# Neighbour maximum over a graph, then three graph attention layers

A Trainium2 kernel in raw Bass, and a series of changes to it. Each change is traced through the code, then its result is given.

`neighbour_max` walks 64 row tiles of the adjacency matrix: the PE transposes the mask into `stage` through two PSUM buffers, counts the neighbours of each 128-column segment into `cnt`, and sums bf16 splits of the features into `sums`. The vector engine takes the eight largest keys of each segment in `extract`, reads the counts, and reduces the candidates to one maximum in `finish`, while a flag starts an exact fallback loop if neighbours were missed. `first_norm` adds the input and collects statistics, and `attention_layer` then runs three times on `X`, streaming the transposed mask from `mask_t`. Engines are ordered by explicit semaphores; the `Tally` class keeps a register with the number of increments of its semaphore that a wait must reach. Each `Phase` ends with a barrier over all engines and frees its semaphores.

## The inputs

The reference program's inputs, by name, type and shape:

~~~text
x: float32 [8192, 128]
adj: int32 [8192, 8192]
L1_gnn_W: float32 [128, 128]
L1_gnn_a: float32 [256, 1]
L2_gnn_W: float32 [128, 128]
L2_gnn_a: float32 [256, 1]
L3_gnn_W: float32 [128, 128]
L3_gnn_a: float32 [256]
~~~

## The kernel

This version passes the check below. Parts that the changes do not touch are left out, as marked.

~~~python
from contextlib import ExitStack
import concourse.bass as bass
from concourse import mybir
F32 = mybir.dt.float32
BF16 = mybir.dt.bfloat16
FP8 = mybir.dt.float8e4
I32 = mybir.dt.int32
U32 = mybir.dt.uint32
U8 = mybir.dt.uint8
ALU = mybir.AluOpType
ACT = mybir.ActivationFunctionType
AXX = mybir.AxisListType.X
P = 128
N = 8192
F = 128
T = N // P
HALF = N // 2
SEG = 128
NSEG = N // SEG
SLOTS = 40
GROUPS = 4
PER = SLOTS // GROUPS
CI = 512
NC = N // CI
TC = CI // P
TRB = 8
HT = HALF // P // TRB
BIG = 3.0e38
EPS = 1e-5
THR = 1e-4
QJ = T // 4
WR = 4
def hold(eng, sem, value):
    eng.wait_ge(sem, value)
    if not isinstance(value, int):
        eng.sem_inc(SPARE[0], 1)
SPARE = []
SEMS = []
class Phase:
    def __init__(self, nc):
        self.nc, self.all = nc, []
    def __enter__(self):
        SEMS[:] = [self.take]
        return self
    def take(self, name):
        self.all.append(self.nc.alloc_semaphore(name=name))
        return self.all[-1]
    def __exit__(self, *_):
        self.nc.all_engine_barrier()
        self.nc.clear_and_free_semaphores(self.all)
        self.nc.all_engine_barrier()
class Steps:
    def __init__(self, eng, sem, base=0):
        self.eng, self.sem, self.base, self.n = eng, sem, base, 0
    def did(self, ins):
        self.n += 1
        ins.then_inc(self.sem, 1)
    def settle(self):
        self.eng.wait_ge(self.sem, self.base + self.n)
    def do(self, ins):
        self.did(ins)
        self.settle()
class Tally:
    def __init__(self, eng, sem, start=0):
        self.eng, self.sem, self.n = eng, sem, 0
        self.reg = eng.alloc_register(f"tally_{sem.name}")
        eng.reg_mov(self.reg, start)
    def wait(self, n=1):
        self.eng.reg_add(self.reg, self.reg, n)
        hold(self.eng, self.sem, self.reg)
    def did(self, ins):
        self.n += 1
        ins.then_inc(self.sem, 1)
    def settle(self):
        n, self.n = self.n, 0
        self.wait(n)
    def do(self, ins):
        self.did(ins)
        self.settle()
def neighbour_max(nc, x, adj, mask_t, x_ext, nm, deg, consts):
    ident_b, iota_b, segbase = consts
    with ExitStack() as ctx:
        sb = lambda n, s, d: ctx.enter_context(nc.sbuf_tensor(n, s, d))
# ... lines 84 to 86 left out
        localb = sb("localb", [P, HALF], BF16)
        stage = sb("stage", [P, T, CI], FP8)
        ring = sb("ring", [P, GROUPS, PER * F], F32)
        xs = sb("xs", [P, 3, T, F], BF16)
        top = sb("top", [P, NSEG, 8], BF16)
        keys = sb("keys", [P, NSEG, 8], F32)
        srt = sb("srt", [P, SLOTS], F32)
        pad = sb("pad", [P, SLOTS], F32)
        junk = sb("junk", [P, T], F32)
        idx = sb("idx", [P, 2, SLOTS], U32)
        part = sb("part", [P, GROUPS + NSEG // 8, F], F32)
        pen = sb("pen", [P, 2, T], BF16)
        pen_t = sb("pen_t", [T, 2, P], BF16)
        counts = sb("counts", [P, T], F32)
        several = sb("several", [P, T], F32)
        found = sb("found", [P, T], F32)
        due = sb("due", [P, T], F32)
        missed = sb("missed", [P, 1], F32)
        missed_all = sb("missed_all", [P, 1], F32)
        flag = sb("flag", [P, 1], I32)
        ones = sb("ones", [P, 1], BF16)
        tp = [ctx.enter_context(nc.psum_tensor(f"tp{i}", [P, TRB, P], BF16)) for i in range(2)]
        cnt = ctx.enter_context(nc.psum_tensor("cnt", [P, T], F32))
        pen_ps = ctx.enter_context(nc.psum_tensor("pen_ps", [T, P], BF16))
        sums = [ctx.enter_context(nc.psum_tensor(f"sums{i}", [P, 8, F], F32)) for i in range(2)]
        x_in = sem("x_in")
        x_copied = sem("x_copied")
        split = sem("split")
        low_ready = sem("low_ready")
        low_in = sem("low_in")
        adj_in = [sem("adj_in0"), sem("adj_in1")]
        mask_ready = sem("mask_ready")
        local_made = sem("local_made")
        transposed = sem("transposed")
        evacuated = sem("evacuated")
        stage_out = sem("stage_out")
        counted = sem("counted")
        cnt_used = sem("cnt_used")
        pen_ready = sem("pen_ready")
        pen_turned = sem("pen_turned")
        pen_in = sem("pen_in")
        sums_ready = sem("sums_ready")
        sums_used = sem("sums_used")
        dve_step = sem("dve_step")
        idx_ready = sem("idx_ready")
        gathered = [sem(f"gathered{g}") for g in range(GROUPS)]
        ring_used = sem("ring_used")
# ... lines 134 to 140 left out
        nm_done = sem("nm_done")
        block = ctx.enter_context(nc.Block())
        lim = xs[:, :, :, :].rearrange("p k t f -> p (k t f)").bitcast(F32)[:, 0:N]
        FJ = 64
        xb = stage[:, :, :].rearrange("p a b -> p (a b)").bitcast(F32)
        tmp = adjb[:, :, :].rearrange("p h n -> p (h n)").bitcast(F32)
        @block.sync
        def _(sp):
# ... lines 149 to 151 left out
            with sp.Fori(1, T) as t:
                for h in range(2):
                    hold(sp, mask_ready, t * 2 - 1 + h)
                    sp.dma_start(adjb[:, h, :], adj[bass.ds(t * P, P), h * HALF:(h + 1) * HALF]).then_inc(adj_in[h], 16)
            sp.wait_ge(flag_ready, 1)
            more = sp.value_load(flag[0:1, 0:1], min_val=0, max_val=1)
            with sp.If(more != 0):
                with sp.Fori(0, T) as t:
                    hold(sp, fb_adj_used, t + 1)
                    sp.dma_start(adjb[:, :, :].rearrange("p h n -> p (h n)"), adj[bass.ds(t * P, P), :]).then_inc(fb_adj, 16)
                    with sp.Fori(0, N // FJ) as s:
                        hold(sp, fb_step, (t * (N // FJ) + s) * 3 + 1)
# ... lines 164 to 167 left out
        def _(pool):
# ... lines 169 to 183 left out
            pool.wait_ge(missed_ready, 1)
            nc.gpsimd.partition_all_reduce(missed_all[:, :], missed[:, :], P, bass.bass_isa.ReduceOp.max).then_inc(missed_shared, 1)
        @block.scalar
        def _(act):
            act.sem_inc(evacuated, 2)
            act.sem_inc(stage_out, 16)
            def turn_in(t, k):
                hold(act, pen_turned, t + 1)
                nc.scalar.activation(pen_t[:, k % 2, :], pen_ps[:, :], ACT.Copy).then_inc(pen_in, 1)
            def stages(it, first):
                for k in range(TC):
# ... lines 195 to 202 left out
                    for b in range(2 * HT):
                        hold(act, transposed, t * 8 + 8 + b + 1)
                        nc.scalar.activation(stage[:, b * TRB:(b + 1) * TRB, k * P:(k + 1) * P],
                                             tp[b % 2][:, :, :], ACT.Copy, saturate=False).then_inc(evacuated, 1)
                    if k or not first:
                        turn_in(t - 1, k - 1)
                hold(act, evacuated, 2 + (it + 1) * 8 * TC)
                act.dma_start(mask_t[bass.ds(it, 1), :, :].rearrange("c p n -> p (c n)"),
                              stage[:, :, :].rearrange("p a b -> p (a b)").bitcast(U8)).then_inc(stage_out, 16)
            stages(0, True)
            with act.Fori(1, T // TC) as it:
                stages(it, False)
            turn_in(T - 1, T - 1)
            act.wait_ge(stage_out, (NC + 1) * 16)
        @block.tensor
        def _(pe):
            pe.sem_inc(transposed, 8)
            pe.wait_ge(split, 5)
            def sum_groups(t, k):
                hold(pe, pen_ready, t + 1)
                nc.tensor.transpose(pen_ps[:, :], pen[:, k % 2, :], ident_b[:, :]).then_inc(pen_turned, 1)
                pe.wait_ge(pen_in, t + 1)
                for e in range(NSEG // 8):
                    pe.wait_ge(sums_used, t * (NSEG // 8) + e + 1)
                    for half in range(2):
                        g0 = 8 * e + 4 * half
                        nc.tensor.matmul(sums[e % 2][:, 4 * half:4 * half + 4, :].rearrange("p g f -> p (g f)"), pen_t[:, k % 2, :],
                                         ident_b[0:T, g0:g0 + 4].unsqueeze(2).to_broadcast([T, 4, F]), start=True, stop=False, skip_group_check=True)
                        for g in range(4):
                            for part_ in range(3):
                                last = nc.tensor.matmul(sums[e % 2][:, 4 * half + g, :], stage[:, g0 + g, k * P:(k + 1) * P], xs[:, part_, g0 + g, :],
                                                        start=False, stop=(part_ == 2), skip_group_check=True)
                    last.then_inc(sums_ready, 1)
            def tiles(it, first):
                for k in range(TC):
                    t = it * TC + k
                    for h in range(2):
                        pe.wait_ge(mask_ready, t * 2 + h + 1)
                        for b in range(HT):
                            pe.wait_ge(evacuated, t * 8 + h * HT + b + 1)
                            for i in range(TRB):
                                j = (b * TRB + i) * P
                                last = nc.tensor.transpose(tp[(h * HT + b) % 2][:, i, :], maskb[:, h, j:j + P], ident_b[:, :])
                            last.then_inc(transposed, 1)
                    hold(pe, evacuated, t * 8 + 8 + 2)
                    hold(pe, cnt_used, t + 1)
                    for g in range(T):
                        last = nc.tensor.matmul(cnt[:, g:g + 1], stage[:, g, k * P:(k + 1) * P], ones[:, :], start=True, stop=True)
                    last.then_inc(counted, 1)
                    if k or not first:
                        sum_groups(t - 1, (k - 1) % TC)
            tiles(0, True)
            with pe.Fori(1, T // TC) as it:
                tiles(it, False)
            sum_groups(T - 1, TC - 1)
        @block.vector
        def _(dve):
            dve.sem_inc(local_made, 2)
            dve.sem_inc(ring_used, GROUPS)
            dve.sem_inc(sums_used, 2)
            dve.sem_inc(cnt_used, 1)
            steps = Tally(dve, dve_step)
            nc.vector.memset(part[0:1, 0, :], -BIG).then_inc(low_ready, 1)
            steps.do(nc.vector.memset(ones[:, :], 1.0))
            dve.wait_ge(x_in, 16)
            for k in range(3):
                nc.vector.tensor_copy(xs[:, k, :, :], nm[:, :, :]).then_inc(split, 1)
                dve.wait_ge(split, 2 * k + 1)
                if k < 2:
                    nc.vector.tensor_tensor(out=nm[:, :, :], in0=nm[:, :, :], in1=xs[:, k, :, :], op=ALU.subtract).then_inc(split, 1)
                    dve.wait_ge(split, 2 * k + 2)
            dve.wait_ge(low_in, 16)
            def extract(t, k):
                for h in range(2):
                    hold(dve, mask_ready, t * 2 + h + 1)
                    nc.vector.tensor_tensor(
                        out=localb[:, :].rearrange("p (s c) -> p s c", c=SEG),
                        in0=maskb[:, h, :].rearrange("p (s c) -> p s c", c=SEG),
                        in1=iota_b[:, :].unsqueeze(1).to_broadcast([P, NSEG // 2, SEG]),
                        op=ALU.mult).then_inc(local_made, 1)
                    hold(dve, local_made, t * 2 + h + 3)
                    for s in range(NSEG // 2):
                        last = nc.vector.max(out=top[:, h * (NSEG // 2) + s, :], in_=localb[:, s * SEG:(s + 1) * SEG])
                    steps.do(last)
                hold(dve, counted, t + 1)
                nc.vector.tensor_copy(counts[:, :], cnt[:, :]).then_inc(cnt_used, 1)
                hold(dve, cnt_used, t + 2)
                c = counts[:, :]
                nc.vector.tensor_scalar(pen[:, k % 2, :], c, 1.0, -BIG, ALU.not_equal, ALU.mult).then_inc(pen_ready, 1)
                steps.did(nc.vector.tensor_scalar(several[:, :], c, 2.0, None, ALU.is_ge))
                steps.did(nc.vector.tensor_reduce(deg[:, bass.ds(t, 1)], c, axis=AXX, op=ALU.add))
                steps.settle()
                steps.did(nc.vector.tensor_tensor(out=junk[:, :], in0=several[:, :], in1=c, op=ALU.mult))
                steps.do(nc.vector.scalar_tensor_tensor(out=keys[:, :, :], in0=top[:, :, :], scalar=0.0, in1=segbase[:, :, :], op0=ALU.is_gt, op1=ALU.mult))
                steps.did(nc.vector.tensor_reduce(due[:, bass.ds(t, 1)], junk[:, :], axis=AXX, op=ALU.add))
                steps.do(nc.vector.tensor_tensor(out=keys[:, :, :], in0=keys[:, :, :], in1=top[:, :, :], op=ALU.add))
                steps.do(nc.vector.tensor_tensor(out=keys[:, :, :], in0=keys[:, :, :], in1=several[:, :].unsqueeze(2).to_broadcast([P, NSEG, 8]), op=ALU.mult))
                for r in range(SLOTS // 8):
                    steps.do(nc.vector.max(out=srt[:, 8 * r:8 * r + 8], in_=keys[:, :, :]))
                    if r + 1 < SLOTS // 8:
                        steps.do(nc.vector.match_replace(out=keys[:, :, :], in_to_replace=srt[:, 8 * r:8 * r + 8], in_values=keys[:, :, :], imm_value=0.0))
                steps.do(nc.vector.tensor_scalar(pad[:, :], srt[:, :], 0.0, float(N + 1), ALU.is_equal, ALU.mult))
                steps.do(nc.vector.scalar_tensor_tensor(out=idx[:, k % 2, :], in0=srt[:, :], scalar=-1.0, in1=pad[:, :], op0=ALU.add, op1=ALU.add))
                dve.sem_inc(idx_ready, 1)
                steps.do(nc.vector.tensor_scalar(pad[:, :], srt[:, :], 0.0, None, ALU.is_gt))
                steps.do(nc.vector.tensor_reduce(found[:, bass.ds(t, 1)], pad[:, :], axis=AXX, op=ALU.add))
            def finish(t):
                for e in range(NSEG // 8):
                    hold(dve, sums_ready, t * (NSEG // 8) + e + 1)
                    nc.vector.tensor_reduce(part[:, GROUPS + e, :], sums[e % 2][:, :, :].rearrange("p g f -> p f g"), axis=AXX,
                                            op=ALU.max).then_inc(sums_used, 1)
                for g in range(GROUPS):
                    hold(dve, gathered[g], (t + 1) * 16 * PER)
                    nc.vector.tensor_reduce(part[:, g, :], ring[:, g, :].rearrange("p (k f) -> p f k", f=F), axis=AXX,
                                            op=ALU.max).then_inc(ring_used, 1)
                hold(dve, ring_used, (t + 2) * GROUPS)
                hold(dve, sums_used, (t + 1) * (NSEG // 8) + 2)
                steps.do(nc.vector.tensor_reduce(nm[:, bass.ds(t, 1), :].rearrange("p o f -> p (o f)"), part[:, :, :].rearrange("p g f -> p f g"),
                                                 axis=AXX, op=ALU.max))
            extract(0, 0)
            with dve.Fori(0, T // 2 - 1) as it:
# ... lines 324 to 328 left out
            finish(T - 1)
            steps.do(nc.vector.tensor_tensor(out=due[:, :], in0=due[:, :], in1=found[:, :], op=ALU.not_equal))
            nc.vector.tensor_reduce(missed[:, :], due[:, :], axis=AXX, op=ALU.max).then_inc(missed_ready, 1)
            dve.wait_ge(missed_shared, 1)
            nc.vector.tensor_copy(flag[:, :], missed_all[:, :]).then_inc(flag_ready, 1)
# ... lines 334 to 336 left out
            with dve.If(more != 0):
# ... lines 338 to 340 left out
                with dve.Fori(0, T) as t:
                    hold(dve, fb_adj, (t + 1) * 16)
                    nc.vector.tensor_scalar(lim, adjb[:, :, :].rearrange("p h n -> p (h n)"), 0.0, 2.0, ALU.not_equal, ALU.mult).then_inc(nm_done, 1)
                    hold(dve, nm_done, t * 3 + 1)
                    nc.vector.tensor_scalar(lim, lim, -1.0, BIG, ALU.add, ALU.mult).then_inc(nm_done, 1)
                    nc.vector.memset(part[:, 0, :], -BIG).then_inc(nm_done, 1)
                    hold(dve, nm_done, t * 3 + 3)
                    with dve.Fori(0, chunks) as s:
                        n = (t * chunks + s) * 3 + 1
                        hold(dve, fb_x, (t * chunks + s + 1) * 16)
                        nc.vector.tensor_tensor(
                            out=tmp.rearrange("p (j f) -> p j f", f=F), in0=xb.rearrange("p (j f) -> p j f", f=F),
                            in1=lim[:, bass.ds(s * FJ, FJ)].unsqueeze(2).to_broadcast([P, FJ, F]), op=ALU.min).then_inc(fb_step, 1)
                        hold(dve, fb_step, n + 1)
                        nc.vector.tensor_reduce(part[:, 1, :], tmp.rearrange("p (j f) -> p f j", f=F), axis=AXX, op=ALU.max).then_inc(fb_step, 1)
                        hold(dve, fb_step, n + 2)
                        nc.vector.tensor_tensor(out=part[:, 0, :], in0=part[:, 0, :], in1=part[:, 1, :], op=ALU.max).then_inc(fb_step, 1)
                        hold(dve, fb_step, n + 3)
                    nc.vector.tensor_copy(nm[:, bass.ds(t, 1), :].rearrange("p o f -> p (o f)"), part[:, 0, :]).then_inc(fb_adj_used, 1)
                    hold(dve, fb_adj_used, t + 2)
def first_norm(nc, x, X, deg, has, stats):
    with ExitStack() as ctx:
        sem = SEMS[0]
        bn = ctx.enter_context(nc.sbuf_tensor("bn0", [P, T, 6], F32))
        xin = ctx.enter_context(nc.sbuf_tensor("xin", [P, T, F], F32))
        x_in, step, bn_done, ag_done = sem("x_again"), sem("step0"), sem("bn_done"), sem("ag_done")
        block = ctx.enter_context(nc.Block())
        @block.sync
        def _(sp):
            sp.dma_start(xin[:, :, :], x.rearrange("(t p) f -> p t f", p=P)).then_inc(x_in, 16)
        @block.vector
        def _(dve):
            s = Steps(dve, step)
            s.do(nc.vector.tensor_scalar(has[:, :], deg[:, :], 1.0, None, ALU.min))
            s.do(nc.vector.tensor_tensor(out=X[:, :, :], in0=X[:, :, :], in1=has[:, :].unsqueeze(2).to_broadcast([P, T, F]), op=ALU.mult))
            dve.wait_ge(x_in, 16)
            s.do(nc.vector.tensor_tensor(out=X[:, :, :], in0=X[:, :, :], in1=xin[:, :, :], op=ALU.add))
            for t in range(T):
                nc.vector.bn_stats(bn[:, t, :], X[:, t, :]).then_inc(bn_done, 1)
            dve.wait_ge(bn_done, T)
            for t in range(T):
                nc.vector.bn_aggr(stats[:, t, :], bn[:, t, :]).then_inc(ag_done, 1)
            dve.wait_ge(ag_done, T)
def normalise(nc, dve, act_sqrt, sqrt_done, s, X, stats, rstd):
    s.do(nc.vector.tensor_scalar(rstd[:, :], stats[:, :, 1], EPS, None, ALU.add))
    dve.sem_inc(act_sqrt, 1)
    s.do(nc.vector.tensor_tensor(out=X[:, :, :], in0=X[:, :, :], in1=stats[:, :, 0].unsqueeze(2).to_broadcast([P, T, F]), op=ALU.subtract))
    dve.wait_ge(sqrt_done, 1)
    s.do(nc.vector.reciprocal(rstd[:, :], rstd[:, :]))
    s.do(nc.vector.tensor_tensor(out=X[:, :, :], in0=X[:, :, :], in1=rstd[:, :].unsqueeze(2).to_broadcast([P, T, F]), op=ALU.mult))
def attention_layer(nc, layer, W, a_src, a_dst, mask_t, X, has, stats, rstd, ident, lastrow, nhd, dest):
    cut = layer == 1
    with ExitStack() as ctx:
        sb = lambda n, s, d: ctx.enter_context(nc.sbuf_tensor(f"{n}_{layer}", s, d))
        names = [0]
        def sem(n):
            names[0] += 1
            return SEMS[0](f"{n}_{layer}")
        XT = sb("XT", [P, N], F32)
        GX = sb("GX", [P, T, F], F32)
        Wn = sb("Wn", [P, F], F32)
        WT = sb("WT", [P, F], F32)
        Wa = sb("Wa", [P, F + 1], F32)
        A3 = sb("A3", [P, 3], F32)
        U3 = sb("U3", [P, 3], F32)
        Urep = sb("Urep", [P, P], F32)
        sdh = sb("sdh", [P, T, 3], F32)
        dm = sb("dm", [P, 1], F32)
        D = sb("D", [P, 1], F32)
        nb = sb("nb", [P, 3], F32)
        E = sb("E", [P, T], F32)
        G = sb("G", [P, T], F32)
        zc = sb("zc", [P, 1], F32)
        mrow = sb("mrow", [1, F + 1], F32)
        cm = sb("cm", [P, P], F32)
        bn = sb("bn", [P, TC, 6], F32)
        mv = sb("mv", [P, TC, 2], F32)
        banks = [ctx.enter_context(nc.psum_tensor(f"bank{i}_{layer}", [P, 512], F32)) for i in range(8)]
        with ExitStack() as pctx:
            psem = lambda n: SEMS[0](f"{n}_{layer}")
            if cut:
                B = pctx.enter_context(nc.sbuf_tensor("B_1", [P, T], F32))
                rest = pctx.enter_context(nc.sbuf_tensor("rest_1", [P, T], F32))
            w_in, act_sqrt, sqrt_done, step = psem("w_in"), psem("act_sqrt"), psem("sqrt_done"), psem("prep_step")
# ... lines 425 to 428 left out
            mean_sb, mean_ps = psem("mean_sb"), psem("mean_ps")
            block = pctx.enter_context(nc.Block())
            NG = T // 4
            @block.sync
            def _(sp):
                sp.dma_start(Wn[:, :], W).then_inc(w_in, 16)
                sp.dma_start(A3[:, 0:1], a_src).then_inc(w_in, 16)
                sp.dma_start(A3[:, 1:2], a_dst).then_inc(w_in, 16)
            @block.gpsimd
            def _(pool):
                pool.wait_ge(dm_sb, 1)
                nc.gpsimd.partition_all_reduce(D[:, :], dm[:, :], P, bass.bass_isa.ReduceOp.max).then_inc(d_all, 1)
            @block.tensor
            def _(pe):
                pe.wait_ge(w_in, 48)
                nc.tensor.transpose(banks[4][:, 0:P], Wn[:, :], ident[:, :]).then_inc(wt_ps, 1)
                pe.wait_ge(wt_sb, 2)
                nc.tensor.matmul(banks[5][:, 0:3], WT[:, :], A3[:, :], start=True, stop=True).then_inc(u_ps, 1)
                if not cut:
                    pe.wait_ge(cm_sb, 1)
                    nc.tensor.matmul(banks[7][:, 0:F], cm[:, :], Wn[:, :], start=True, stop=True).then_inc(wa_ps, 1)
                pe.wait_ge(x_ready, 1)
                for g in range(NG):
                    if g >= 4:
                        pe.wait_ge(ev, g - 3)
                    for k in range(4):
                        last = nc.tensor.transpose(banks[g % 4][:, k * P:(k + 1) * P], X[:, 4 * g + k, :], ident[:, :])
                    last.then_inc(tr, 1)
                pe.wait_ge(u_sb, 2)
                pe.wait_ge(ev, NG)
                for t in range(T):
                    last = nc.tensor.matmul(banks[6][:, 3 * t:3 * t + 3], XT[:, t * P:(t + 1) * P], U3[:, :], start=True, stop=True)
                last.then_inc(sd_ps, 1)
                if not cut:
                    pe.wait_ge(mean_sb, 1)
                    nc.tensor.matmul(banks[4][0:1, 0:F], zc[:, :], Wn[:, :], start=True, stop=True).then_inc(mean_ps, 1)
            @block.scalar
            def _(act):
                act.wait_ge(act_sqrt, 1)
                nc.scalar.activation(rstd[:, :], rstd[:, :], ACT.Sqrt).then_inc(sqrt_done, 1)
                for g in range(NG):
                    act.wait_ge(tr, g + 1)
                    nc.scalar.activation(XT[:, g * CI:(g + 1) * CI], banks[g % 4][:, :], ACT.Copy).then_inc(ev, 1)
                act.wait_ge(nb_sb, 1)
                nc.scalar.activation(E[:, :], sdh[:, :, 1], ACT.Exp, bias=nb[:, 0:1], scale=0.8).then_inc(egb, 1)
                nc.scalar.activation(G[:, :], sdh[:, :, 1], ACT.Exp, bias=nb[:, 1:2], scale=0.2).then_inc(egb, 1)
                if cut:
                    nc.scalar.activation(B[:, :], sdh[:, :, 1], ACT.Exp, bias=nb[:, 2:3]).then_inc(egb, 1)
            @block.vector
            def _(dve):
# ... lines 479 to 496 left out
                s.do(nc.vector.tensor_copy(sdh[:, :, :].rearrange("p t c -> p (t c)"), banks[6][:, 0:3 * T]))
                nc.vector.tensor_reduce(dm[:, :], sdh[:, :, 1], axis=AXX, op=ALU.max).then_inc(dm_sb, 1)
                dve.wait_ge(d_all, 1)
                for k, r in enumerate((-0.8, -0.2, -1.0)):
# ... lines 501 to 503 left out
                if not cut:
                    s.do(nc.vector.tensor_reduce(zc[:, :], XT[:, :], axis=AXX, op=ALU.add))
                    s.do(nc.vector.tensor_scalar(zc[:, :], zc[:, :], 1.0 / N, None, ALU.mult))
                    dve.sem_inc(mean_sb, 1)
                dve.wait_ge(egb, 3 if cut else 2)
                if cut:
                    v = sdh[:, :, 2]
# ... lines 511 to 559 left out
        PO = CI // 2
        made = [0]
        def chunks(eng, chunk, end, say_last=False):
            chunk(0, 0, True)
            with eng.Fori(0, NC // 2 - 1) as it:
                chunk(it * 2 + 1, 1, False)
                chunk(it * 2 + 2, 0, False)
            if say_last:
                chunk(NC - 1, 1, False, True)
            else:
                chunk(NC - 1, 1, False)
            end(NC - 1, 1)
        @block.sync
        def _(sp):
            def load(c, b, k):
                src = mask_t[bass.ds(c, 1), :, :].rearrange("c p (t n) -> p (c t) n", n=CI)
                sp.dma_start(m[:, b, k * QJ:(k + 1) * QJ, :].bitcast(U8), src[:, k * QJ:(k + 1) * QJ, :]).then_inc(mask_in[b][k], 16)
            for b in range(2):
                for k in range(4):
                    load(b, b, k)
            with sp.Fori(0, NC // 2 - 1) as it:
                for b in range(2):
                    for k in range(4):
                        hold(sp, w_made, (it * 2 + b) * T + (k + 1) * QJ)
                        load(it * 2 + b + 2, b, k)
        if not cut:
            @block.gpsimd
            def _(pool):
                def load(c, b):
                    pool.dma_start(nhc[0:1, b, :], nhd[:, bass.ds(c * CI, CI)]).then_inc(nh_in[b], 16)
                for b in range(2):
                    load(b, b)
                with pool.Fori(0, NC // 2 - 1) as it:
                    for b in range(2):
                        hold(pool, post_ps, it * 2 + b + 1)
                        load(it * 2 + b + 2, b)
        @block.tensor
        def _(pe):
            def row_terms(c):
                if cut:
                    pe.wait_ge(rep_used, c + 1)
                nc.tensor.matmul(banks[7][:, :], Urep[:, :], XT[:, bass.ds(c * CI, CI)], start=True, stop=True).then_inc(z_ps, 1)
            def post(c, b):
                if not cut:
# ... lines 604 to 606 left out
                for k in range(TC):
# ... lines 608 to 612 left out
                    else:
                        nc.tensor.matmul(out[:, o:o + F + 1], lhs, Wa[:, :], start=True, stop=False)
                        last = nc.tensor.matmul(out[:, o:o + F + 1], nhc[0:1, b, k * P:(k + 1) * P], mrow[0:1, :], start=False, stop=True)
                last.then_inc(post_ps, 1)
            def chunk(c, b, first, last_chunk=False):
                if first:
                    row_terms(0)
                if cut:
                    for j in range(T):
# ... lines 622 to 624 left out
                        nc.tensor.matmul(banks[4][0:8, :], dest["kg"][:, j, :], u[:, j % 4, :], start=(j == 0), stop=False)
                        nc.tensor.matmul(banks[4][0:8, :], dest["km"][:, j, :], m[:, b, j, :], start=False, stop=(j == T - 1)).then_inc(g_used, 1)
                    pe.wait_ge(den_sb, c + 1)
                    pe.wait_ge(z_made, c + 1)
                    for k in range(3):
                        last = nc.tensor.matmul(banks[5 + k][:, :], dest["sel"][0:8, k, :], den7[:, :], start=True, stop=True)
                    last.then_inc(rep_ps, 1)
                for j in range(T):
                    if j == 8 and not first and not cut:
# ... lines 634 to 637 left out
                    last = nc.tensor.matmul(acc[b][:, :], GX[:, j, :], w[:, j % WR, :], start=(j == 0), stop=(j == T - 1))
                    last.then_inc(w_used, 1)
            w_in_order = Tally(pe, w_made)
            g_in_order = Tally(pe, g_made) if cut else None
# ... lines 642 to 644 left out
            def take(c, b):
                hold(act, w_used, WR + (c + 1) * T)
                hold(act, num_used, c + 1)
                if not cut:
                    nc.scalar.activation(num[:, :], acc[b][:, :], ACT.Copy).then_inc(num_ready, 1)
            def expo(c):
                hold(act, mn_done, c + 1)
                nc.scalar.activation(ex[:, :, :], ex[:, :, :], ACT.Exp).then_inc(ex_done, 1)
# ... lines 653 to 670 left out
            def end(c, b):
                if not cut:
                    take(c, b)
                expo(c)
            chunks(act, chunk, end)
        @block.vector
        def _(dve):
# ... lines 678 to 688 left out
            def scale_sums(c, b):
                hold(dve, w_used, WR + (c + 1) * T)
                s = post_steps
                s.do(nc.vector.tensor_tensor(out=num[:, :], in0=acc[b][:, :], in1=ratio[:, :], op=ALU.mult))
                s.did(nc.vector.tensor_tensor(out=num[:, :], in0=num[:, :], in1=XT[:, bass.ds(c * CI, CI)], op=ALU.add))
                s.settle()
                dve.sem_inc(num_ready, 1)
            def post(c, b):
# ... lines 697 to 712 left out
                dve.sem_inc(post_used, 1)
                nc.vector.tensor_scalar(ex[:, :, :], hp[:, :, :], 0.0, None, ALU.min).then_inc(mn_done, 1)
                hold(dve, ex_done, c + 1)
                s.do(nc.vector.scalar_tensor_tensor(out=hp[:, :, :], in0=hp[:, :, :], scalar=0.0, in1=ex[:, :, :], op0=ALU.max, op1=ALU.add))
# ... lines 717 to 725 left out
            def chunk(c, b, first):
# ... lines 727 to 752 left out
                    def keep(j):
                        nc.vector.scalar_tensor_tensor(out=u[:, j % 4, :], in0=theta[:, :], scalar=E[:, j:j + 1], in1=m[:, b, j, :],
                                                       op0=ALU.is_le, op1=ALU.mult).then_inc(u_made, 1)
# ... lines 756 to 772 left out
                hold(dve, w_made, (c + 1) * T)
                dve.sem_inc(q_used, 1)
            def wait_of(c, b):
                return (c - b + 2) * 8
            def end(c, b):
                if cut:
                    scale_sums(c, b)
                post(c, b)
            chunks(dve, chunk, end)
def program(nc, x, adj, W1, a1, W2, a2, W3, a3, out):
    mask_t = nc.dram_tensor("mask_t", [NC, P, T * CI], U8, kind="Internal").ap()
    x_ext = nc.dram_tensor("x_ext", [N + 1, F], F32, kind="Internal").ap()
    nhd = nc.dram_tensor("nhd", [1, N], F32, kind="Internal").ap()
    with ExitStack() as ctx:
        SPARE[:] = [ctx.enter_context(nc.semaphore("spare"))]
        sb = lambda n, s, d: ctx.enter_context(nc.sbuf_tensor(n, s, d))
        X = sb("X", [P, T, F], F32)
        ident = sb("ident", [P, P], F32)
        lastrow = sb("lastrow", [P, P], F32)
        deg = sb("deg", [P, T], F32)
        has = sb("has", [P, T], F32)
        nohas = sb("nohas", [P, T], F32)
        nhT = sb("nhT", [T, P], F32)
        stats = sb("stats", [P, T, 2], F32)
        rstd = sb("rstd", [P, T], F32)
        sel = sb("sel", [8, 3, P], F32)
        with Phase(nc), ExitStack() as c0:
            sb0 = lambda n, s, d: c0.enter_context(nc.sbuf_tensor(n, s, d))
            ident_b = sb0("ident_b", [P, P], BF16)
            iota_b = sb0("iota_b", [P, SEG], BF16)
            segbase = sb0("segbase", [P, NSEG, 8], F32)
            with ExitStack() as c1:
                iota_i = c1.enter_context(nc.sbuf_tensor("iota_i", [P, NSEG * 8], I32))
                made, used, again = (SEMS[0](n) for n in ("made", "used", "again"))
                block = c1.enter_context(nc.Block())
                @block.gpsimd
                def _(pool):
# ... lines 810 to 816 left out
                    s.do(nc.gpsimd.iota(iota_i[:, :], pattern=[[SEG, NSEG], [0, 8]], base=0, channel_multiplier=0))
                    s.do(nc.gpsimd.memset(sel[:, :, :], 1.0))
                    for k in range(3):
                        s.do(nc.gpsimd.affine_select(out=sel[:, k, :], in_=sel[:, k, :], compare_op=ALU.is_ge, fill=0.0, base=-3 * k, pattern=[[0, P]], channel_multiplier=1))
                        hi = (2, 5, 6)[k]
                        s.do(nc.gpsimd.affine_select(out=sel[:, k, :], in_=sel[:, k, :], compare_op=ALU.is_ge, fill=0.0, base=hi, pattern=[[0, P]], channel_multiplier=-1))
                @block.vector
                def _(dve):
                    dve.wait_ge(made, 5)
                    nc.vector.tensor_copy(ident_b[:, :], ident[:, :]).then_inc(used, 1)
                    nc.vector.tensor_copy(iota_b[:, :], iota_i[:, 0:SEG]).then_inc(used, 1)
                    dve.wait_ge(made, 6)
                    nc.vector.tensor_copy(segbase[:, :, :].rearrange("p s e -> p (s e)"), iota_i[:, :]).then_inc(again, 1)
                    dve.wait_ge(again, 1)
            neighbour_max(nc, x, adj, mask_t, x_ext, X, deg, (ident_b, iota_b, segbase))
            first_norm(nc, x, X, deg, has, stats)
        with Phase(nc), ExitStack() as c2:
            tps = c2.enter_context(nc.psum_tensor("tps", [T, P], F32))
            a, b, c, d = (SEMS[0](n) for n in ("nh_a", "nh_b", "nh_c", "nh_d"))
            block = c2.enter_context(nc.Block())
            @block.vector
            def _(dve):
                nc.vector.tensor_scalar(nohas[:, :], has[:, :], -1.0, 1.0, ALU.mult, ALU.add).then_inc(a, 1)
                dve.wait_ge(b, 1)
                nc.vector.tensor_copy(nhT[:, :], tps[:, :]).then_inc(c, 1)
            @block.tensor
            def _(pe):
                pe.wait_ge(a, 1)
                nc.tensor.transpose(tps[:, :], nohas[:, :], ident[:, :]).then_inc(b, 1)
            @block.sync
            def _(sp):
                sp.wait_ge(c, 1)
                sp.dma_start(nhd.rearrange("o (t p) -> (o t) p", p=P), nhT[:, :]).then_inc(d, 16)
                sp.wait_ge(d, 16)
        kg = sb("kg", [P, T, 8], BF16)
        km = sb("km", [P, T, 8], BF16)
        dest = {"kg": kg, "km": km, "sel": sel}
        with Phase(nc):
            attention_layer(nc, 1, W1, a1[0:F, :], a1[F:2 * F, :], mask_t, X, has, stats, rstd, ident, lastrow, nhd, dest)
        with Phase(nc):
            attention_layer(nc, 2, W2, a2[0:F, :], a2[F:2 * F, :], mask_t, X, has, stats, rstd, ident, lastrow, nhd, dest)
        with Phase(nc):
            attention_layer(nc, 3, W3, a3[F:2 * F, :], a3[0:F, :], mask_t, X, has, stats, rstd, ident, lastrow, nhd, dest)
        with Phase(nc), ExitStack() as c3:
            step, want, got, done, ready = (SEMS[0](n) for n in ("fstep", "want", "got", "written", "ready"))
            block = c3.enter_context(nc.Block())
            @block.vector
            def _(dve):
                normalise(nc, dve, want, got, Steps(dve, step), X, stats, rstd)
                dve.sem_inc(ready, 1)
            @block.scalar
            def _(act):
                act.wait_ge(want, 1)
                nc.scalar.activation(rstd[:, :], rstd[:, :], ACT.Sqrt).then_inc(got, 1)
            @block.sync
            def _(sp):
                sp.wait_ge(ready, 1)
                sp.dma_start(out.rearrange("(t p) f -> p t f", p=P), X[:, :, :]).then_inc(done, 16)
                sp.wait_ge(done, 16)
_INS = ["x", "adj", "L1_gnn_W", "L1_gnn_a", "L2_gnn_W", "L2_gnn_a", "L3_gnn_W", "L3_gnn_a"]
def kernel(**inputs):
# ... lines 878 to 882 left out
    for name in _INS:
# ... lines 884 to 887 left out
        args.append(nc.dram_tensor(f"in_{name}", a.shape, mybir.dt.from_np(a.dtype), kind="ExternalInput").ap())
    out = nc.dram_tensor("out", (N, F), F32, kind="ExternalOutput").ap()
# ... lines 890 to 893 left out
~~~

## The check

Each version is built for the chip and then run in the instruction-level simulator with its race detector on. The run must end, and the outputs must be finite and agree with the reference within bounds. A version can fail by a data race (a PSUM bank conflict among them), a semaphore race, a deadlock, NaN or inf, wrong values, a read of memory that it has not written, or a refusal by the build. The simulator fills memory that was never written with NaN and refuses most reads of bytes that still belong to an earlier tile.

## Change 1, to the kernel above

~~~diff
--- before.py
+++ after.py
@@ -97,7 +97,6 @@
         part = sb("part", [P, GROUPS + NSEG // 8, F], F32)
         pen = sb("pen", [P, 2, T], BF16)
         pen_t = sb("pen_t", [T, 2, P], BF16)
-        counts = sb("counts", [P, T], F32)
         several = sb("several", [P, T], F32)
         found = sb("found", [P, T], F32)
         due = sb("due", [P, T], F32)
@@ -106,7 +105,7 @@
         flag = sb("flag", [P, 1], I32)
         ones = sb("ones", [P, 1], BF16)
         tp = [ctx.enter_context(nc.psum_tensor(f"tp{i}", [P, TRB, P], BF16)) for i in range(2)]
-        cnt = ctx.enter_context(nc.psum_tensor("cnt", [P, T], F32))
+        cnt = ctx.enter_context(nc.psum_tensor("cnt", [P, 2, T], F32))
         pen_ps = ctx.enter_context(nc.psum_tensor("pen_ps", [T, P], BF16))
         sums = [ctx.enter_context(nc.psum_tensor(f"sums{i}", [P, 8, F], F32)) for i in range(2)]
         x_in = sem("x_in")
@@ -121,7 +120,6 @@
         evacuated = sem("evacuated")
         stage_out = sem("stage_out")
         counted = sem("counted")
-        cnt_used = sem("cnt_used")
         pen_ready = sem("pen_ready")
         pen_turned = sem("pen_turned")
         pen_in = sem("pen_in")
@@ -219,7 +217,7 @@
             pe.sem_inc(transposed, 8)
             pe.wait_ge(split, 5)
             def sum_groups(t, k):
-                hold(pe, pen_ready, t + 1)
+                pe.wait_ge(pen_ready, t + 1)
                 nc.tensor.transpose(pen_ps[:, :], pen[:, k % 2, :], ident_b[:, :]).then_inc(pen_turned, 1)
                 pe.wait_ge(pen_in, t + 1)
                 for e in range(NSEG // 8):
@@ -244,10 +242,9 @@
                                 j = (b * TRB + i) * P
                                 last = nc.tensor.transpose(tp[(h * HT + b) % 2][:, i, :], maskb[:, h, j:j + P], ident_b[:, :])
                             last.then_inc(transposed, 1)
-                    hold(pe, evacuated, t * 8 + 8 + 2)
-                    hold(pe, cnt_used, t + 1)
+                    pe.wait_ge(evacuated, t * 8 + 8 + 2)
                     for g in range(T):
-                        last = nc.tensor.matmul(cnt[:, g:g + 1], stage[:, g, k * P:(k + 1) * P], ones[:, :], start=True, stop=True)
+                        last = nc.tensor.matmul(cnt[:, k % 2, g:g + 1], stage[:, g, k * P:(k + 1) * P], ones[:, :], start=True, stop=True)
                     last.then_inc(counted, 1)
                     if k or not first:
                         sum_groups(t - 1, (k - 1) % TC)
@@ -260,10 +257,9 @@
             dve.sem_inc(local_made, 2)
             dve.sem_inc(ring_used, GROUPS)
             dve.sem_inc(sums_used, 2)
-            dve.sem_inc(cnt_used, 1)
             steps = Tally(dve, dve_step)
             nc.vector.memset(part[0:1, 0, :], -BIG).then_inc(low_ready, 1)
-            steps.do(nc.vector.memset(ones[:, :], 1.0))
+            steps.did(nc.vector.memset(ones[:, :], 1.0))
             dve.wait_ge(x_in, 16)
             for k in range(3):
                 nc.vector.tensor_copy(xs[:, k, :, :], nm[:, :, :]).then_inc(split, 1)
@@ -283,11 +279,9 @@
                     hold(dve, local_made, t * 2 + h + 3)
                     for s in range(NSEG // 2):
                         last = nc.vector.max(out=top[:, h * (NSEG // 2) + s, :], in_=localb[:, s * SEG:(s + 1) * SEG])
-                    steps.do(last)
+                steps.did(last)
                 hold(dve, counted, t + 1)
-                nc.vector.tensor_copy(counts[:, :], cnt[:, :]).then_inc(cnt_used, 1)
-                hold(dve, cnt_used, t + 2)
-                c = counts[:, :]
+                c = cnt[:, k % 2, :]
                 nc.vector.tensor_scalar(pen[:, k % 2, :], c, 1.0, -BIG, ALU.not_equal, ALU.mult).then_inc(pen_ready, 1)
                 steps.did(nc.vector.tensor_scalar(several[:, :], c, 2.0, None, ALU.is_ge))
                 steps.did(nc.vector.tensor_reduce(deg[:, bass.ds(t, 1)], c, axis=AXX, op=ALU.add))
@@ -305,7 +299,7 @@
                 steps.do(nc.vector.scalar_tensor_tensor(out=idx[:, k % 2, :], in0=srt[:, :], scalar=-1.0, in1=pad[:, :], op0=ALU.add, op1=ALU.add))
                 dve.sem_inc(idx_ready, 1)
                 steps.do(nc.vector.tensor_scalar(pad[:, :], srt[:, :], 0.0, None, ALU.is_gt))
-                steps.do(nc.vector.tensor_reduce(found[:, bass.ds(t, 1)], pad[:, :], axis=AXX, op=ALU.add))
+                steps.did(nc.vector.tensor_reduce(found[:, bass.ds(t, 1)], pad[:, :], axis=AXX, op=ALU.add))
             def finish(t):
                 for e in range(NSEG // 8):
                     hold(dve, sums_ready, t * (NSEG // 8) + e + 1)
~~~

The change gives `cnt` two halves that the vector engine reads directly, removes `counts` and `cnt_used`, replaces two PE `hold` calls with plain waits, and drops or defers several `steps` settles. Two things are to be checked: whether the remaining PE waits keep each `cnt` half intact until its reads end, and whether the deferred `steps` increments keep `localb` safe and match the settles in every `dve.Fori` iteration.

For tile t the PE writes one half of `cnt`; four DVE ops in `extract` read it (into `pen`, `several`, `deg` and `junk`), and tile t + 2 writes it again. In between the PE issues `sum_groups` for t, which at e = 7 waits for `sums_used` at 8t + 8. The preload gives 2 and earlier `finish` calls 8t, so six come from `finish(t)`. Those reduces need `sums_ready` above 8t, hence `pen_ready` at t + 1 from `extract` of t. `finish(t)` therefore stands behind that `extract` and its settles, and the half is not rewritten before its reads end.

In `extract(0, 0)`, h = 0, a `tensor_tensor` fills all 4096 columns of `localb`, and 32 `nc.vector.max` ops read them. `steps.did(last)` now follows the h loop, so none of the 32 increments any semaphore, and no wait ahead of the next write to `localb` covers them. At h = 1 the next `tensor_tensor` waits only for `mask_ready` at 2 and overwrites `localb`: a data race. It precedes `dve.Fori`, so the pending `found` count is not reached.

Verdict: it fails with a data race.

Result: the version failed with a data race.

~~~text
RaceCondition: Single-core race (core 0)
WRITE(localb) without proper synchronization with prior op READ(localb) which is DVE instruction #12, but this WRITE is only synchronized with DVE instructions through #11.
Prior Instruction I-3952 : DVE Max wait:S[local_made]>=3 out=[dt.bfloat16@top_set:[[512, 128], [1, 8]]] in=[dt.bfloat16@localb_set:[[4096, 128], [1, 128]]] 
Current Instruction I-3985 : DVE TensorTensor wait:S[mask_ready]>=2 out=[dt.bfloat16@localb_set:[[4096, 128], [1, 4096]]] in=[dt.bfloat16@maskb_set+4096:[[8192, 128], [1, 4096]], dt.bfloat16@iota_b_set:[[128, 128], [0, 32], [1, 128]]] op=AluOpType.mult  update:S[local_made]++1
~~~

## Change 2, to the kernel above

~~~diff
--- before.py
+++ after.py
@@ -263,7 +263,7 @@
             dve.sem_inc(cnt_used, 1)
             steps = Tally(dve, dve_step)
             nc.vector.memset(part[0:1, 0, :], -BIG).then_inc(low_ready, 1)
-            steps.do(nc.vector.memset(ones[:, :], 1.0))
+            steps.did(nc.vector.memset(ones[:, :], 1.0))
             dve.wait_ge(x_in, 16)
             for k in range(3):
                 nc.vector.tensor_copy(xs[:, k, :, :], nm[:, :, :]).then_inc(split, 1)
~~~

The change replaces `steps.do` with `steps.did` on the memset of `ones`, so the vector engine no longer waits for it there and its increment is left to a later settle. Two things are to be checked: whether `ones` is sure to be written before the PE's first matmul into `cnt` reads it, and whether the pending `dve_step` increment is settled exactly once, before `dve.Fori` is entered.

`ones` is written by one DVE memset and read by the PE matmuls into `cnt`. The PE program waits at `pe.wait_ge(split, 5)` before its first transpose or matmul. The five increments of `split` come from three `nc.vector.tensor_copy` and two subtracts, all behind the memset on the DVE queue, with waits for 1, 2, 3 and 4 between them. `ones` is therefore written before any PE matmul.

`did` sets `n` to 1 and leaves the register at 0. No line before `extract(0, 0)` uses `steps` again. There, at h = 0, `steps.do(last)` makes `n` 2, and `settle` clears it and waits for `dve_step` at 2. The memset and the last maximum supply exactly two increments. `extract` ends with a `steps.do` on `found`, so `n` is 0 when `dve.Fori` is entered, and no iteration's register addition includes the memset.

Verdict: it passes the check.

Result: the version passed the check.

## Change 3, to the kernel above

~~~diff
--- before.py
+++ after.py
@@ -791,8 +791,6 @@
         lastrow = sb("lastrow", [P, P], F32)
         deg = sb("deg", [P, T], F32)
         has = sb("has", [P, T], F32)
-        nohas = sb("nohas", [P, T], F32)
-        nhT = sb("nhT", [T, P], F32)
         stats = sb("stats", [P, T, 2], F32)
         rstd = sb("rstd", [P, T], F32)
         sel = sb("sel", [8, 3, P], F32)
@@ -831,6 +829,8 @@
             neighbour_max(nc, x, adj, mask_t, x_ext, X, deg, (ident_b, iota_b, segbase))
             first_norm(nc, x, X, deg, has, stats)
         with Phase(nc), ExitStack() as c2:
+            nohas = c2.enter_context(nc.sbuf_tensor("nohas", [P, T], F32))
+            nhT = c2.enter_context(nc.sbuf_tensor("nhT", [T, P], F32))
             tps = c2.enter_context(nc.psum_tensor("tps", [T, P], F32))
             a, b, c, d = (SEMS[0](n) for n in ("nh_a", "nh_b", "nh_c", "nh_d"))
             block = c2.enter_context(nc.Block())
@@ -850,7 +850,8 @@
                 sp.wait_ge(d, 16)
         kg = sb("kg", [P, T, 8], BF16)
         km = sb("km", [P, T, 8], BF16)
-        dest = {"kg": kg, "km": km, "sel": sel}
+        tiny = sb("tiny", [P, 1], F32)
+        dest = {"kg": kg, "km": km, "sel": sel, "tiny": tiny}
         with Phase(nc):
             attention_layer(nc, 1, W1, a1[0:F, :], a1[F:2 * F, :], mask_t, X, has, stats, rstd, ident, lastrow, nhd, dest)
         with Phase(nc):
~~~

The change moves `nohas` and `nhT` from the whole-program scope into the `c2` scope, and adds an SBUF tensor `tiny` that is passed on in `dest`. Two things are to be checked: whether every access to `nohas` and `nhT`, the store to `nhd` included, is complete before their bytes can be reused, and whether no instruction reads `tiny` before something writes it.

In the `c2` block the DVE writes all of `nohas` and raises `a`; the PE waits for `a`, transposes it into `tps` and raises `b`. The DVE waits for `b`, copies all of `tps` into `nhT` and raises `c`. The sync engine waits for `c`, starts the store to `nhd`, and stays at `sp.wait_ge(d, 16)`. The Trainium skill's page "DMA: Bandwidth & Descriptors" states that the full 16 means that all data landed. Closing `c2` frees 256 and 512 bytes per partition, and `Phase.__exit__` then issues `all_engine_barrier()` before `kg`, `km`, `tiny` or any layer tensor is used. If they take bytes that `c0` held, the first `Phase` has already ended with the same barrier. Neither name is an argument of `attention_layer` or an entry of `dest`, so later phases cannot touch them.

`tiny` takes 4 bytes per partition and enters `dest` under a new key. The kernel before the diff has only `kg`, `km` and `sel` there and builds, so none of its lines indexes `dest["tiny"]`; the diff adds no such line either. No instruction reads the unwritten bytes.

Verdict: it passes the check.

Result: the version passed the check.
